# A change to a kernel

A Trainium2 kernel in Tile for eight cores. Each change is traced through the code before it is run; then its result is given, and at the end why.

## The inputs

From the reference program:

~~~python
kernel_name = 'mk_prb_d1_jaxref_r4_4adf6a'
~~~

The reference program's inputs, by name, type and shape, before any split over the cores:

~~~text
L0_attn_x: bfloat16 [1, 2048, 512]
L0_attn_x_q: bfloat16 [1, 1, 512]
L0_attn_x_k: bfloat16 [1, 1, 512]
L0_attn_x_v: bfloat16 [1, 1, 512]
L0_attn_Wq: bfloat16 [512, 512]
L0_attn_Wk: bfloat16 [512, 512]
L0_attn_Wv: bfloat16 [512, 512]
L0_attn_emb0: bfloat16 [1, 1, 512]
L0_attn_emb1: bfloat16 [1, 1, 512]
L0_ffn_Wr: bfloat16 [64, 512]
L0_ffn_router_bias: bfloat16 [64]
L0_ffn_affinity: bfloat16 [64, 4]
L0_ffn_te_W1: bfloat16 [256, 512]
L0_ffn_te_b1: bfloat16 [256]
L0_ffn_te_W2: bfloat16 [4, 256]
L0_ffn_te_b2: bfloat16 [4]
L0_ffn_Wg: bfloat16 [64, 512, 128]
L0_ffn_Wu: bfloat16 [64, 512, 128]
L0_ffn_Wd: bfloat16 [64, 128, 512]
L0_ffn_Sg: bfloat16 [2, 512, 512]
L0_ffn_Su: bfloat16 [2, 512, 512]
L0_ffn_Sd: bfloat16 [2, 512, 512]
~~~

## The kernel

This version passes the check below. Parts that the changes do not touch are left out, as marked.

~~~python
import numpy as np
import ml_dtypes
import concourse.bass as bass
from concourse import mybir
from concourse.kernels.custom_comms.mesh import (
    tile_mesh_allgather_device,
    tile_mesh_alltoall_device,
)
BF = mybir.dt.bfloat16
F32 = mybir.dt.float32
I32 = mybir.dt.int32
U32 = mybir.dt.uint32
ALU = mybir.AluOpType
ACTF = mybir.ActivationFunctionType
AX = mybir.AxisListType
ALL = [list(range(8))]
NT = 20
NTS = 16
CAP = 152
RH = 8 * CAP
NX = NT - 8
T = 2048
TH = 0.001
def input_shard_spec():
    return {"L0_attn_x": (None, ("core_a", "core_b", "hbm"), None)}
def kernel(tc, ins, outs):
# ... lines 27 to 32 left out
    rows = lambda a: np.tile(np.asarray(a, dtype=np.float64)[None, :], (128, 1))
# ... lines 34 to 46 left out
    def build(parts, dt):
        off, o = {}, 0
        for n, a in parts:
            off[n] = (o, a.shape[1])
            o += a.shape[1]
        return off, np.concatenate([a for _, a in parts], 1).astype(dt)
# ... lines 53 to 58 left out
    xn_own_d = nc.dram_tensor("xn_own_d", [256, 512], BF)
    ret_d = nc.dram_tensor("ret_d", [2 * RH, 512], BF)
    xn_all_d = ret_d[0:T, :]
    rcv_d = [nc.dram_tensor(f"rcv{i}_d", [RH + 16, 512], BF) for i in range(2)]
    from contextlib import ExitStack
    with ExitStack() as st:
        cst = st.enter_context(tc.tile_pool(name="cst", bufs=1))
        wk = st.enter_context(tc.tile_pool(name="wk", bufs=2))
        ps = st.enter_context(tc.tile_pool(name="ps", bufs=1, space=bass.MemoryType.PSUM))
        def ps1(tag, shape, dt=F32):
            return ps.tile(list(shape), dt, tag=tag, bufs=2 if tag in "Sgy" else 1, name="ps" + tag)
        def psS(shape=(128, 512), dt=F32):
            return ps1("S", shape, dt)
        turn = [0]
        def psR(shape=(128, 512), dt=F32):
            turn[0] += 1
            return ps1("Sg"[turn[0] % 2], shape, dt)
        ET = mybir.EngineType
        with tc.manual_schedule():
            def after(dma, ev):
                tc.add_manual_dep(getattr(dma, "ins", dma), getattr(ev, "ins", ev).name, mybir.DependencyInfo(mybir.DependencyClass.Sync, mybir.DependencyReason.DATA), reason="keep the DMA rings short")
            cbt = cst.tile(list(cb.shape), BF, name="cbt")
            cft = cst.tile(list(cf.shape), F32, name="cft")
            B = lambda n: cbt[:, offb[n][0]:offb[n][0] + offb[n][1]]
            C = lambda n: cft[:, offf[n][0]:offf[n][0] + offf[n][1]]
            xo = cst.tile([128, 2, 512], BF, name="xo")
            Wr_n = cst.tile([64, 512], BF, name="Wr_n")
            te1_n = cst.tile([128, 2, 512], BF, name="te1_n")
            te2_n = cst.tile([4, 256], BF, name="te2_n")
            aff = cst.tile([128, 64, 4], BF, name="aff")
            b1 = cst.tile([128, 2], BF, name="b1")
            b2 = cst.tile([128, 4], BF, name="b2")
            rb = cst.tile([128, 64], BF, name="rb")
            bef = cst.tile([1, 1024], BF, name="bef")
            ownm = cst.tile([128, 16], F32, name="ownm")
            mix = cst.tile([128, 3, 4], BF, name="mix")
            wn = {c: cst.tile([128, 4, 512], BF, name="wn" + c) for c in "qkv"}
            def load_wn(c):
                return nc.sync.dma_start(out=wn[c][:], in_=ins["L0_attn_W" + c][:, :].rearrange("(o p) d -> p o d", p=128))
# ... lines 98 to 109 left out
            kbt = cst.tile([65, T], BF, name="kbt")
            qb = cst.tile([65, T], BF, name="qb")
            va = cst.tile([128, 16, 65], BF, name="va")
            zero = cst.tile([128, 512], BF, name="zero")
# ... lines 114 to 118 left out
            warm = cst.tile([1, 2], F32, name="warm")
            nc.gpsimd.memset(warm[:], 0.0)
            nc.scalar.activation(warm[:, 0:1], warm[:, 0:1], ACTF.Gelu)
            bs = cst.tile([128, 2, 6], F32, name="bs")
            mv = cst.tile([128, 2, 2], F32, name="mv")
# ... lines 124 to 127 left out
            rs = cst.tile([128, 2], F32, name="rs")
            ve = cst.tile([128, 2], F32, name="ve")
            nc.vector.tensor_scalar(ve[:], mv[:, :, 1], 1e-5, None, op0=ALU.add)
            mh = cst.tile([128, 2], F32, name="mh")
            nc.gpsimd.memset(mh[:], -0.5)
            nc.gpsimd.tensor_tensor(rs[:], ve[:], mh[:], op=ALU.pow)
            xn = cst.tile([128, 2, 512], BF, name="xn")
            for i in range(2):
                nc.vector.tensor_scalar(xn[:, i, :], xo[:, i, :], mv[:, i, 0:1], rs[:, i:i + 1], op0=ALU.subtract, op1=ALU.mult)
            xT = cst.tile([128, 4, 256], BF, name="xT")
            pt = ps1("t", [128, 4, 256], BF)
            for k in range(4):
                for i in range(2):
                    nc.tensor.transpose(pt[:, k, i * 128:(i + 1) * 128], xo[:, i, k * 128:(k + 1) * 128], identb)
            nc.scalar.copy(xT[:], pt[:])
            pw = ps1("o", [128, 4, 64], BF)
            for k in range(4):
                nc.tensor.transpose(pw[:, k, :], Wr_n[:, k * 128:(k + 1) * 128], identb[0:64, 0:64])
            WrT = cst.tile([128, 4, 64], BF, name="WrT")
            nc.vector.tensor_copy(WrT[:], pw[:])
            te1T = cst.tile([128, 4, 256], BF, name="te1T")
            pt3 = psS((128, 4, 256), BF)
            for k in range(4):
                for o in range(2):
                    nc.tensor.transpose(pt3[:, k, o * 128:(o + 1) * 128], te1_n[:, o, k * 128:(k + 1) * 128], identb)
            nc.scalar.copy(te1T[:], pt3[:])
            pt4 = ps1("y", [128, 2, 4], BF)
            for o in range(2):
                nc.tensor.transpose(pt4[:, o, :], te2_n[:, o * 128:(o + 1) * 128], identb[0:4, 0:4])
            te2T = cst.tile([128, 2, 4], F32, name="te2T")
            nc.vector.tensor_copy(te2T[:], pt4[:])
            pm = ps1("y", [128, 8])
            for k in range(4):
                for i in range(2):
# ... lines 162 to 164 left out
            xms = cst.tile([128, 8], F32, name="xms")
            ev_xms = nc.vector.tensor_copy(xms[:], pm[:])
            xma = cst.tile([128, 8, 8], F32, name="xma")
# ... lines 168 to 173 left out
            emb = cst.tile([128, 2, 512], BF, name="emb")
            embh = cst.tile([128, 2, 64], BF, name="embh")
# ... lines 176 to 178 left out
            WgS = cst.tile([128, 2, 8, 4, 128], BF, name="WgS")
            WdS = cst.tile([128, 8, 512], BF, name="WdS")
            Sgu = cst.tile([128, 2, 2, 4, 512], BF, name="Sgu", tag="big0")
            Sg, Su = Sgu[:, 0], Sgu[:, 1]
            Sd = cst.tile([128, 2, 4, 512], BF, name="Sd")
            def load_w(w, h):
                nmn = ("Wg", "Wu")[w]
                return nc.sync.dma_start(out=WgS[:, w, h * 4:h * 4 + 4].rearrange("p e k f -> p e (k f)"), in_=ins["L0_ffn_" + nmn][bass.ds(pid * 8 + h * 4, 4), :, :].rearrange("e (p k) f -> p e (k f)", k=4))
            def load_d(h):
                return nc.sync.dma_start(out=WdS[:, h * 4:h * 4 + 4], in_=ins["L0_ffn_Wd"][bass.ds(pid * 8 + h * 4, 4), :, :].rearrange("e f d -> f e d"))
            def load_s(tl, nmn, i):
                return nc.sync.dma_start(out=tl[:, i], in_=ins["L0_ffn_" + nmn][i].rearrange("(k p) d -> p k d", p=128))
            tile_mesh_allgather_device(tc, xn_all_d, xn_own_d[:, :], replica_groups=ALL)
            load_s(Sg, "Sg", 0)
            xnT = cst.tile([128, 4, 257], BF, name="xnT")
# ... lines 194 to 198 left out
            mixf = cst.tile([128, 3, 4], F32, name="mixf")
            nc.vector.tensor_copy(mixf[:], mix[:])
            D = cst.tile([128, 4, 256], BF, name="D")
            inT = cst.tile([128, 3, 4, 256], BF, name="inT")
            def mixin(ci):
                for k in range(4):
                    nc.scalar.activation(inT[:, ci, k, :], D[:, k, :], ACTF.Copy, scale=mixf[:, ci, k:k + 1])
            def mixadd(ci):
                nc.vector.tensor_add(inT[:, ci, :, :], inT[:, ci, :, :], xnT[:, :, 1:257])
            wT = {c: cst.tile([128, 4, 512], BF, name=f"wT{c}") for c in "qkv"}
            def wtrans(c, hs=(0, 1), eng=None):
                for h in hs:
                    ptw = psR((128, 2, 512), BF)
                    for k in range(2):
                        for o in range(4):
                            nc.tensor.transpose(ptw[:, k, o * 128:(o + 1) * 128], wn[c][:, o, (2 * h + k) * 128:(2 * h + k + 1) * 128], identb)
                    (eng or nc.scalar.copy)(wT[c][:, 2 * h:2 * h + 2, :], ptw[:])
            pr = ps1("o", [128, 3, 64])
            for k in range(4):
                nc.tensor.matmul(pr[:, 2, :], B("ones"), WrT[:, k, :], start=(k == 0), stop=(k == 3))
# ... lines 219 to 221 left out
            cs = cst.tile([128, 64], F32, name="cs")
            nc.vector.tensor_copy(cs[:], pr[:, 2, :])
            Lraw = cst.tile([128, 2, 64], F32, name="Lraw")
            nm = cst.tile([128, 2], F32, name="nm")
            nc.vector.tensor_scalar(nm[:], mv[:, :, 0], -1.0, None, op0=ALU.mult)
            for i in range(2):
                tmp = wk.tile([128, 64], F32, name="tmpl")
                nc.vector.scalar_tensor_tensor(tmp[:], cs[:], nm[:, i:i + 1], pr[:, i, :], op0=ALU.mult, op1=ALU.add)
                nc.vector.tensor_scalar(Lraw[:, i, :], tmp[:], rs[:, i:i + 1], None, op0=ALU.mult)
            LBr = cst.tile([128, 2, 64], F32, name="LBr")
            bc2 = lambda ap: ap.unsqueeze(1).to_broadcast([128, 2, 64])
            nc.vector.tensor_tensor(LBr[:], Lraw[:], bc2(rb[:]), op=ALU.add)
            wtrans("q", (0,))
            xmT = cst.tile([128, 4], F32, name="xmT")
            nc.vector.tensor_reduce(out=xmT[:], in_=xma[:, :, 0:4].rearrange("p r k -> p k r"), axis=AX.X, op=ALU.add)
            xmh = cst.tile([128, 2, 4], BF, name="xmh")
            nc.vector.tensor_copy(xmh[:, 0, :], xmT[:])
            nc.vector.tensor_sub(xmh[:, 1, :], xmT[:], xmh[:, 0, :])
            prv = cst.tile([128, 4, 8], F32, name="prv")
# ... lines 241 to 243 left out
            nc.vector.tensor_sub(D[:], xnT[:, :, 0:256], xnT[:, :, 1:257])
            ph = ps1("t", [128, 2])
            for o in range(2):
                for k in range(4):
                    for w in range(2):
                        nc.tensor.matmul(ph[:, o:o + 1], te1T[:, k, o * 128:(o + 1) * 128], xmh[:, w, k:k + 1], start=(k == 0 and w == 0), stop=(k == 3 and w == 1))
            h1 = cst.tile([128, 2, 128], F32, name="h1")
            for o in range(2):
                nc.scalar.activation(h1[:, o, :], ph[:, o:o + 1].to_broadcast([128, 128]), ACTF.Gelu, bias=b1[:, o:o + 1], scale=1.0 / T)
            wtrans("q", (1,))
            pz = ps1("t", [128, 4])
            for o in range(2):
                nc.tensor.matmul(pz[:], h1[:, o, :], te2T[:, o, :], start=(o == 0), stop=(o == 1))
            nc.scalar.activation(warm[:, 1:2], warm[:, 1:2], ACTF.Exp)
            z = cst.tile([128, 4], F32, name="z")
            ev_z = nc.vector.tensor_add(z[:], pz[:], b2[:])
            zm = cst.tile([128, 4], F32, name="zm")
# ... lines 261 to 269 left out
            dom = cst.tile([128, 64], F32, name="dom")
            daf = cst.tile([128, 64, 4], F32, name="daf")
            nc.vector.tensor_tensor(daf[:], aff[:], z[:].unsqueeze(1).to_broadcast([128, 64, 4]), op=ALU.mult)
            nc.vector.tensor_reduce(out=dom[:], in_=daf[:], axis=AX.X, op=ALU.add)
            qks = cst.tile([128, 8, 256], BF, name="qks")
            qks4 = qks[:].rearrange("p (m two) t -> p two m t", two=2)
            def qk(ci, c, hs=None):
                for h in (range(2) if hs is None else hs):
                    pq = psR((128, 2, 256))
                    for m in range(2):
                        for k in range(4):
                            nc.tensor.matmul(pq[:, m, :], wT[c][:, k, (2 * h + m) * 128:(2 * h + m + 1) * 128], inT[:, ci, k, :], start=(k == 0), stop=(k == 3))
                    for two in range(2):
                        nc.scalar.copy(qks4[ci * 64:(ci + 1) * 64, two, 2 * h:2 * h + 2], pq[two * 64:(two + 1) * 64])
            LB = cst.tile([128, 2, 64], F32, name="LB")
            nc.vector.tensor_tensor(LB[:], LBr[:], bc2(dom[:]), op=ALU.add)
            v8 = cst.tile([128, 2, 8], F32, name="v8")
            rep = cst.tile([128, 2, 64], F32, name="rep")
# ... lines 288 to 292 left out
            M = cst.tile([128, 2, 64], BF, name="M")
            nc.vector.tensor_tensor(M[:], LB[:], rep[:], op=ALU.is_gt)
            pk = ps1("y", [128, 6, 64])
            for i in range(2):
                nc.tensor.matmul(pk[:, 0, :], B("ones"), M[:, i, :], start=(i == 0), stop=(i == 1))
            cown = cst.tile([1, 64], BF, name="cown")
            nc.scalar.copy(cown[:], pk[0:1, 0, :])
            mixadd(0)
            embm = cst.tile([128, 512], F32, name="embm")
            base = cst.tile([128, 2, 512], F32, name="base")
            cnt = cst.tile([1, 8, 64], BF, name="cnt")
# ... lines 304 to 308 left out
            nc.tensor.matmul(pk[:, 1, :], B("ustr"), M[:, 0, :], start=True, stop=True)
            nc.tensor.matmul(pk[:, 2, :], B("ones"), M[:, 0, :], start=True, stop=False)
            nc.tensor.matmul(pk[:, 2, :], B("ustr"), M[:, 1, :], start=False, stop=True)
            nc.tensor.matmul(pk[:, 3, :], B("ustr"), M[:, 1, :], start=True, stop=True)
            for i in range(2):
                nc.tensor.matmul(pk[:, 4 + i, :], B("ones"), M[:, i, :], start=True, stop=True)
            pb = ps1("t", [128, 2, 64])
            inc = cst.tile([128, 2, 64], BF, name="inc")
            Mf = M[:].rearrange("p i e -> p (i e)")
            incf = inc[:].rearrange("p i e -> p (i e)")
            nc.vector.tensor_tensor_scan(incf, B("rm64"), Mf, 0.0, op0=ALU.mult, op1=ALU.add)
            rk = cst.tile([128, 5, 64], F32, name="rk")
# ... lines 321 to 333 left out
            A = cst.tile([128, 8, 256], BF, name="A", tag="te1T")
            tile_mesh_alltoall_device(tc, A[:], qks[:], "R p S t -> S p R t", replica_groups=ALL)
            loc = cst.tile([128, 2, 64], F32, name="loc")
            nc.vector.tensor_tensor_scan(loc[:].rearrange("p i e -> p (i e)"), B("rm8"), rk[:, 3:5, :].rearrange("p i e -> p (i e)"), 0.0, op0=ALU.mult, op1=ALU.add)
            nc.vector.tensor_sub(loc[:], loc[:], rk[:, 3:5, :])
            Qp = cst.tile([128, 2, 64], F32, name="Qp")
            nc.vector.tensor_tensor(Qp[:], rk[:, 0:3:2, :], loc[:], op=ALU.add)
            nc.vector.tensor_scalar(Qp[:], Qp[:], 255.0, None, op0=ALU.min)
            def pick(dst, src):
                for i in range(2):
                    for j in range(4):
                        junk = wk.tile([128, 64], F32, name="junk", bufs=4)
                        nc.vector.scalar_tensor_tensor(junk[:], inc[:, i, :], float(j + 1), src[:, i, :], op0=ALU.is_equal, op1=ALU.mult, accum_out=dst[:, i * 4 + j:i * 4 + j + 1])
            w8 = lambda n, dt=F32: cst.tile([128, 8], dt, name=n)
            nti = cst.tile([128, 2, 64], I32, name="nti")
# ... lines 349 to 351 left out
            ntx = cst.tile([128, 64], F32, name="ntx")
            nc.vector.tensor_scalar(ntx[:], nti[:, 1, :], -1.0, 0.0, op0=ALU.add, op1=ALU.max)
            gr = cst.tile([128, 2, 64], F32, name="gr")
            nc.vector.tensor_tensor(gr[:], rk[:, 0:2, :], bc2(pb[:, 0, :]), op=ALU.add)
            Xi = cst.tile([128, 64], F32, name="Xi")
            nc.vector.tensor_tensor_scan(Xi[:], B("rm8")[:, 0:64], ntx[:], 0.0, op0=ALU.mult, op1=ALU.add)
            dd = cst.tile([128, 64], F32, name="dd")
# ... lines 359 to 361 left out
            tt = cst.tile([128, 2, 64], F32, name="tt")
# ... lines 363 to 369 left out
            pji = cst.tile([128, 4, 8], I32, name="pji")
# ... lines 371 to 374 left out
            hl = cst.tile([128, 3, 8], F32, name="hl")
# ... lines 376 to 379 left out
            hb = cst.tile([128, 2, 8], BF, name="hb")
            nc.vector.tensor_copy(hb[:], hl[:, 1:3, :])
            shg = cst.tile([128, 8, 256], BF, name="shg", tag="wTk")
            shu = cst.tile([128, 8, 2, 256], BF, name="shu")
            def shared_in(m):
                pg = psR((128, 2, 256))
                for w, tl in ((0, Sg), (1, Su)):
                    for k in range(4):
                        nc.tensor.matmul(pg[:, w, :], tl[:, m // 4, k, (m % 4) * 128:(m % 4 + 1) * 128], xnT[:, k, 1:257], start=(k == 0), stop=(k == 3))
                nc.scalar.activation(shg[:, m, :], pg[:, 0, :], ACTF.Tanh, scale=0.5)
                nc.scalar.copy(shu[:, m], pg[:])
            after(load_d(0), ev_hl)
            oh0 = cst.tile([128, 8, 128], BF, name="oh0", tag="xn")
            oh = cst.tile([128, 2, 8, 128], BF, name="oh")
            hoh = cst.tile([128, 8, 8 * NT], BF, name="hoh", tag="bef")
            ptb = ps1("o", [128, 2, 8 * NT])
            b8 = lambda ap, n: ap.unsqueeze(2).to_broadcast([128, 8, n])
            nc.vector.tensor_tensor(oh0[:], B("iota128").unsqueeze(1).to_broadcast([128, 8, 128]), b8(hb[:, 0, :], 128), op=ALU.is_equal)
            for c in range(5):
# ... lines 399 to 412 left out
            tb = cst.tile([128, 8, 2, NT], BF, name="tb")
            ev_tb = nc.vector.tensor_copy(tb[:].rearrange("p s w n -> p w s n"), ptb[:].rearrange("p w (s n) -> p w s n", s=8))
            rt = cst.tile([128, 8, 2, NT], BF, name="rt")
            tile_mesh_alltoall_device(tc, rt[:].rearrange("p r v n -> p r (v n)"), tb[:].rearrange("p s v n -> p s (v n)"), "R p S f -> S p R f", replica_groups=ALL)
            Af = A[:].rearrange("p r t -> p (r t)")
            hold = cst.tile([128, T], BF, name="hold", tag="wnq")
            up = cst.tile([128, T], BF, name="up", tag="wnk")
# ... lines 420 to 422 left out
            wn_ = lambda n, dt=F32: cst.tile([128, NT], dt, name=n)
            nz = cst.tile([128, 8, NT], F32, name="nz")
            ev_nz = nc.vector.scalar_tensor_tensor(nz[:], rt[:, :, 0, :], 0.0, C("src256").unsqueeze(2).to_broadcast([128, 8, NT]), op0=ALU.not_equal, op1=ALU.mult)
            so, s1, s2, ab = wn_("so"), wn_("s1"), wn_("s2"), wn_("ab")
            nc.vector.tensor_reduce(out=so[:], in_=nz[:].rearrange("p r n -> p n r"), axis=AX.X, op=ALU.add)
            nc.vector.tensor_reduce(out=s1[:], in_=rt[:, :, 0, :].rearrange("p r n -> p n r"), axis=AX.X, op=ALU.add)
            nc.vector.tensor_scalar(ab[:], s1[:], -1.0, 0.0, op0=ALU.add, op1=ALU.max)
            gidx, sidx = wn_("gidx", I32), wn_("sidx", I32)
            ev_g = nc.vector.tensor_tensor(gidx[:], ab[:], so[:], op=ALU.add)
            after(load_w(0, 1), ev_tb)
            load_w(1, 1)
            vs = cst.tile([128, 2, 512], BF, name="vs", tag="xT")
            for i in range(2):
                pv_ = psR()
                for k in range(4):
                    nc.tensor.matmul(pv_[:], inT[:, 2, k, i * 128:(i + 1) * 128], wT["v"][:, k, :], start=(k == 0), stop=(k == 3))
                nc.scalar.activation(vs[:, i, :], pv_[:], ACTF.Tanh, scale=0.5)
            xgs = []
            for s in range(NTS):
                xg = cst.tile([128, 512], BF, name=f"xg{s}")
                ev = nc.gpsimd.indirect_dma_start(out=xg[:], out_offset=None, in_=ret_d[:, :], in_offset=bass.IndirectOffsetOnAxis(ap=gidx[:, s:s + 1], axis=0))
                xgs.append(xg)
                if s == 2:
                    tile_mesh_alltoall_device(tc, va[:].rearrange("p (r i) f -> p r i f", i=2)[:, :, :, 0:64], vs[:], "R p i (S f) -> S p R i f", replica_groups=ALL)
                late = {2: lambda: load_s(Sg, "Sg", 1), 4: lambda: load_s(Su, "Su", 1), 6: lambda: load_d(1), 12: lambda: load_s(Sd, "Sd", 0), 14: lambda: load_s(Sd, "Sd", 1)}
                if s in late:
                    after(late[s](), ev)
            bits = cst.tile([128, T], BF, name="bits", tag="oh")
            for s in range(NTS, NT):
                xgs.append(cst.tile([128, 512], BF, name=f"xg{s}"))
            nc.vector.tensor_tensor_scan(bits[:], up[:], hold[:], -0.5, op0=ALU.max, op1=ALU.min)
            Xo = cst.tile([128, 8, 8], F32, name="Xo")
            Xow = w8("Xow")
            tec = cst.tile([128, NX, 8], F32, name="tec")
            tef = cst.tile([128, NX], F32, name="tef")
            xti = cst.tile([1, 1], I32, name="xti")
            tei = cst.tile([128, NX], I32, name="tei")
            def extra_experts():
                nc.vector.tensor_tensor(Xo[:], Xi[:].rearrange("p (c e) -> p e c", c=8), ownm[:, 0:8].unsqueeze(1).to_broadcast([128, 8, 8]), op=ALU.mult)
                nc.vector.tensor_reduce(out=Xow[:], in_=Xo[:], axis=AX.X, op=ALU.add)
                nc.vector.tensor_tensor(tec[:], C("iotx").unsqueeze(2).to_broadcast([128, NX, 8]), Xow[:].unsqueeze(1).to_broadcast([128, NX, 8]), op=ALU.is_ge)
                nc.vector.tensor_reduce(out=tef[:], in_=tec[:], axis=AX.X, op=ALU.add)
                nc.vector.tensor_scalar(xti[:], Xow[0:1, 7:8], float(NTS - 8), None, op0=ALU.is_gt)
                nc.vector.tensor_scalar(tei[:], tef[:], 7.0, None, op0=ALU.min)
            fst = {}
            def fT(s0, eng, mid=None):
                pair = (s0, s0 + 1)
                ptx = ps1("t", [128, 2, 4, 128], BF)
                xgT = [wk.tile([128, 4, 128], BF, name=f"xgT{b}", bufs=2) for b in range(2)]
                for b, s in enumerate(pair):
                    xgk = xgs[s][:].rearrange("s (p k) -> s k p", k=4)
                    for k in range(4):
                        nc.tensor.transpose(ptx[:, b, k, :], xgk[:, k, :], identb)
                    if mid:
                        eng(xgT[b][:], ptx[:, b])
                        if b == 0:
                            mid()
                if not mid:
                    for b in range(2):
                        eng(xgT[b][:], ptx[:, b])
                fst[s0] = xgT
            def fG(s0):
                pair = (s0, s0 + 1)
                xgT = fst[s0]
                pg = ps1("g", [128, 2, 2, 128])
                wdv = {}
                for b, s in enumerate(pair):
                    if s < 8:
                        wgv = lambda w, k: WgS[:, w, s, k, :]
                        wdv[s] = WdS[:, s, :]
                    else:
                        ev = xev[s - 8]
                        wgv = lambda w, k: WgS[:, w, bass.ds(ev, 1), k, :].rearrange("p a f -> p (a f)")
                        wdv[s] = WdS[:, bass.ds(ev, 1), :].rearrange("p a d -> p (a d)")
                    for w in range(2):
                        for k in range(4):
                            nc.tensor.matmul(pg[:, w, b, :], wgv(w, k), xgT[b][:, k, :], start=(k == 0), stop=(k == 3))
                th = wk.tile([128, 2, 128], F32, name="the", bufs=3)
                nc.scalar.activation(th[:], pg[:, 0], ACTF.Tanh, scale=0.5)
                fst[s0] = (pg, th, wdv)
            def fH(s0):
                pg, th, wdv = fst[s0]
                nc.vector.scalar_tensor_tensor(th[:], th[:], 1.0, pg[:, 0], op0=ALU.add, op1=ALU.mult)
                hT = wk.tile([128, 2, 128], BF, name="hT", bufs=3)
                nc.vector.tensor_tensor(hT[:], th[:], pg[:, 1], op=ALU.mult)
                fst[s0] = (hT, wdv)
            def fY(s0, eng):
                pair = (s0, s0 + 1)
                hT, wdv = fst[s0]
                py = [ps1("y", [128, 512]) for b in range(2)]
                ye = [wk.tile([128, 512], BF, name=f"ye{b}", bufs=3) for b in range(2)]
                for b, s in enumerate(pair):
                    nc.tensor.matmul(py[b][:], hT[:, b, :], wdv[s], start=True, stop=True)
                for b, s in enumerate(pair):
                    (nc.scalar.copy if b else eng)(ye[b][:], py[b][:])
                fst[s0] = ye
            def fS(s0):
                ye = fst[s0]
                for b, s in enumerate((s0, s0 + 1)):
                    ins_ = nc.gpsimd.indirect_dma_start(out=ret_d[:, :], out_offset=bass.IndirectOffsetOnAxis(ap=sidx[:, s:s + 1], axis=0), in_=ye[b][:], in_offset=None, bounds_check=2 * RH - 1, oob_is_err=False)
                    ins_ = getattr(ins_, "ins", ins_)
                    if s:
                        tc.declare_no_dep(ins_, group="ret", reason="the slots of different tiles return to different rows")
                    tc.add_to_no_dep_group("ret", ins_)
            qt = qb[:].rearrange("p (g b i q) -> p g b i q", g=2, b=4, i=2)
            atts = [cst.tile([128, 8, 64], BF, name=f"att{i}") for i in range(2)]
            def score(i, g, jt):
                b0 = max(0, -((8 * g + i - jt) // 2))
                w = 512 - b0 * 128
                diag = 8 * g + 2 * b0 + i == jt
                pS = psR() if i else psS()
                nc.tensor.matmul(pS[:, 0:w], kbt[:, jt * 128:(jt + 1) * 128], qt[:, g, b0:4, i, :], start=True, stop=not diag)
                if diag:
                    nc.tensor.matmul(pS[:, 0:128], identb, B("neg"), start=False, stop=True)
                Pt = wk.tile([128, 512], BF, name="Pt", bufs=5)
                nc.scalar.activation(Pt[:, 0:w], pS[:, 0:w], ACTF.Exp, scale=4.0)
                return Pt, b0 * 128, w
            def value(i, g, jt, po, sc):
                Pt, lo, w = sc
                nc.tensor.matmul(po[:, lo:512], va[:, jt, :], Pt[:, 0:w], start=(jt == 0), stop=(jt == 8 * g + 6 + i))
            def norm_a(po):
                oT = wk.tile([65, 512], BF, name="oT")
                nc.vector.tensor_copy(oT[:], po[:])
                return oT
            lastn = [None]
            def norm_b(i, g, oT):
                pot = psS((128, 4, 66), BF)
                for b in range(4):
                    nc.tensor.transpose(pot[:, b, 0:65], oT[:, b * 128:(b + 1) * 128], identb[0:65, 0:65])
                rd = wk.tile([128, 4], F32, name="rd")
                nc.vector.reciprocal(rd[:], pot[:, :, 64])
                nc.vector.tensor_scalar(rd[:], rd[:], 0.5, None, op0=ALU.mult)
                for b in range(4):
                    lastn[0] = nc.vector.scalar_tensor_tensor(atts[i][:, g * 4 + b, :], pot[:, b, 0:64], rd[:, b:b + 1], dE[:], op0=ALU.mult, op1=ALU.mult)
            def attention(i):
                pend, tail = [], []
                for _ in range(1):
                    for g in range(2):
                        po = ps1("o", [65, 512])
                        for jt in range(8 * g + 7 + i):
                            pend.append((i, g, jt, po, score(i, g, jt)))
# ... lines 564 to 580 left out
            units = [attention(i) for i in range(2)]
            def att_(n, i=0):
                for _ in range(n):
                    next(units[i], None)
            V_ = nc.vector.tensor_copy
            A_ = nc.scalar.copy
            hsT = cst.tile([128, 8, 256], BF, name="hsT", tag="wTq")
            def shared_h(m):
                nc.vector.scalar_tensor_tensor(hsT[:, m:m + 2, :], shg[:, m:m + 2, :], 1.0, shu[:, m:m + 2, 0, :], op0=ALU.add, op1=ALU.mult)
                nc.vector.tensor_tensor(hsT[:, m:m + 2, :], hsT[:, m:m + 2, :], shu[:, m:m + 2, 1, :], op=ALU.mult)
            shared_in(2)
            fT(0, A_, lambda: shared_in(3))
            nc.vector.tensor_copy(kbt[0:64, :], bits[64:128, :])
            nc.vector.tensor_copy(qb[0:64, :], bits[0:64, :])
            extra_experts()
            fG(0)
            fT(2, V_)
            fH(0)
            att_(1)
            fG(2)
            fT(4, V_)
            att_(1)
            fY(0, V_)
            xv = nc.values_load(xti[0:1, 0:1], engines=[ET.Pool], min_val=0, max_val=1)
            with tc.If(xv > 0):
# ... lines 606 to 609 left out
            neg_ = wn_("neg_")
            nc.vector.tensor_scalar(neg_[:], ab[:], 128.0, float(RH), op0=ALU.is_ge, op1=ALU.mult)
            nc.vector.tensor_add(s2[:], s2[:], neg_[:])
            pad_ = wn_("pad_")
            nc.vector.tensor_scalar(pad_[:], s1[:], 0.0, 100000.0, op0=ALU.is_equal, op1=ALU.mult)
            nc.vector.tensor_add(sidx[:], s2[:], pad_[:])
            fH(2)
            dE = cst.tile([128, 64], F32, name="dE")
            nc.vector.tensor_tensor(dE[:], embh[:, 1, :], embh[:, 0, :], op=ALU.subtract)
            am = cst.tile([128, 2], F32, name="am")
            amb = cst.tile([128, 512], I32, name="amb", tag="te1T")
            def bits_max():
                bi = bits[:].bitcast(I32)
                nc.vector.tensor_tensor(amb[:], bi[:, 0:512], bi[:, 512:1024], op=ALU.bitwise_or)
                for w in (256, 128):
                    nc.vector.tensor_tensor(amb[:, 0:w], amb[:, 0:w], amb[:, w:2 * w], op=ALU.bitwise_or)
                nc.vector.tensor_reduce(out=am[:, 1:2], in_=amb[:, 0:128].bitcast(BF), axis=AX.X, op=ALU.max, apply_absolute_value=True)
            hm = cst.tile([128, 2, 8], I32, name="hm")
            ovf = w8("ovf")
            def ovf_bits():
                nc.vector.tensor_scalar(hm[:, 0, :], pji[:, 1, :], 63, None, op0=ALU.bitwise_and)
                nc.vector.tensor_scalar(hm[:, 1, :], pji[:, 1, :], 6, None, op0=ALU.arith_shift_right)
                nc.vector.tensor_scalar(ovf[:], hm[:, 0, :], float(NT), None, op0=ALU.is_ge)
                nc.vector.tensor_tensor(ovf[:], ovf[:], ovq[:], op=ALU.max)
                nc.vector.tensor_scalar(ovf[:], ovf[:], 1.0, None, op0=ALU.min)
            L = cst.tile([128, 2, 64], F32, name="L")
            nmx = cst.tile([128, 2, 4], F32, name="nmx")
            E = cst.tile([128, 2, 64], F32, name="E")
            sE = cst.tile([128, 2, 64], F32, name="sE")
            wj = w8("wj")
            def weights_a():
                nc.vector.tensor_tensor(L[:], Lraw[:], bc2(dom[:]), op=ALU.add)
                nc.vector.tensor_reduce(out=nmx[:, :, 0], in_=L[:], axis=AX.X, op=ALU.max, negate=True)
                for i in range(2):
                    nc.scalar.activation(E[:, i, :], L[:, i, :], ACTF.Exp, bias=nmx[:, i, 0:1], accum_out=nmx[:, i, 1:2])
                    nc.vector.scalar_tensor_tensor(sE[:, i, :], E[:, i, :], 1.0, M[:, i, :], op0=ALU.mult, op1=ALU.mult, accum_out=nmx[:, i, 2:3])
            bad = cst.tile([128, 3], BF, name="bad")
            def bad_a():
                nc.vector.tensor_reduce(out=am[:, 0:1], in_=ovf[:], axis=AX.X, op=ALU.max)
                nc.vector.tensor_scalar(am[:, 1:2], am[:, 1:2], 0.5, 1.0, op0=ALU.is_le, op1=ALU.subtract)
                nc.vector.tensor_copy(bad[:, 0:1], am[:, 0:1])
                nc.vector.tensor_scalar(bad[:, 1:2], am[:, 1:2], -1.0, None, op0=ALU.mult)
                nc.vector.tensor_scalar(bad[:, 2:3], Xow[:, 7:8], float(NTS - 8), None, op0=ALU.is_gt)
            badi = cst.tile([1, 4], I32, name="badi")
            def bad_b():
                pbad = ps1("t", [1, 3])
                nc.tensor.matmul(pbad[:], B("ones")[:, 0:1], bad[:], start=True, stop=True)
                nc.vector.tensor_scalar(badi[:, 0:3], pbad[:], 0.0, None, op0=ALU.is_gt)
                with nc.allow_low_precision("flags"):
                    nc.vector.tensor_reduce(out=badi[:, 3:4], in_=pbad[:, 0:2], axis=AX.X, op=ALU.max)
            nov, rrow = w8("nov"), w8("rrow")
            rri = w8("rri", I32)
            dg = cst.tile([128, 8, 128], BF, name="dg", tag="xn")
            def weights_c():
                nc.vector.scalar_tensor_tensor(nmx[:, :, 3], nmx[:, :, 1], 1e-8, nmx[:, :, 2], op0=ALU.mult, op1=ALU.add)
                nc.vector.reciprocal(nmx[:, :, 3], nmx[:, :, 3])
                nc.vector.scalar_tensor_tensor(rrow[:], hm[:, 1, :], float(CAP), hl[:, 2, :], op0=ALU.mult, op1=ALU.add)
                nc.vector.tensor_scalar(nov[:], ovf[:], -1.0, 1.0, op0=ALU.mult, op1=ALU.add)
                for i in range(2):
                    nc.vector.scalar_tensor_tensor(wj[:, i * 4:i * 4 + 4], wj[:, i * 4:i * 4 + 4], nmx[:, i, 3:4], nov[:, i * 4:i * 4 + 4], op0=ALU.mult, op1=ALU.mult)
                nc.vector.scalar_tensor_tensor(rrow[:], ovf[:], 16384.0, rrow[:], op0=ALU.mult, op1=ALU.add)
                nc.vector.tensor_scalar(rri[:], rrow[:], float(RH), None, op0=ALU.min)
            def diag_w():
                for c in range(8):
                    nc.vector.tensor_scalar(dg[:, c, :], identb, wj[:, c:c + 1], None, op0=ALU.mult)
            def weights_b(i):
                for j in range(4):
                    junk = wk.tile([128, 64], F32, name="junk", bufs=4)
                    nc.vector.scalar_tensor_tensor(junk[:], inc[:, i, :], float(j + 1), sE[:, i, :], op0=ALU.is_equal, op1=ALU.mult, accum_out=wj[:, i * 4 + j:i * 4 + j + 1])
            ex = {
                1: lambda: shared_h(0),
                2: lambda: shared_h(2),
                3: lambda: weights_a(),
                4: lambda: (weights_b(0), shared_h(4)),
                5: lambda: (weights_b(1), bits_max()),
                6: lambda: (shared_h(6), bad_a()),
                7: lambda: bad_b(),
            }
            _, xev = nc.values_load_multi_w_load_instructions(tei[0:1, 0:NTS - 8], engines=[ET.PE], min_val=0, max_val=7, skip_runtime_bounds_check_because="tei counts the experts already passed, at least 0, and is clamped to 7")
            fS(0)
            ovf_bits()
            att_(1)
            shared_in(4)
            att_(1)
            for k in range(1, 8):
                s0 = 2 * k
                if k < 6:
                    fT(s0 + 4, V_)
                att_(1)
                ex[k]()
                if k < 7:
                    fG(s0 + 2)
                if k in (1, 2, 3):
                    shared_in(4 + k)
                else:
                    att_(1)
                fY(s0, V_)
                fS(s0)
                if k < 7:
                    fH(s0 + 2)
                att_(1)
            FIVE = [ET.PE, ET.Activation, ET.DVE, ET.SP, ET.Pool]
            bt = nc.values_load(badi[0:1, 2:3], engines=FIVE, min_val=0, max_val=1)
            with tc.If(bt > 0):
                _, xe2 = nc.values_load_multi_w_load_instructions(tei[0:1, NTS - 8:NX], engines=[ET.PE], min_val=0, max_val=7, skip_runtime_bounds_check_because="tei counts the experts already passed, at least 0, and is clamped to 7")
                xev = list(xev) + list(xe2)
                for s in range(NTS, NT, 2):
                    fT(s, V_)
                    fG(s)
                    fH(s)
                    fY(s, V_)
                    fS(s)
            pfs = {}
            def shared_mm(i, tag):
                pf = pfs[i] = ps1(tag, [128, 512])
                for m in range(8):
                    nc.tensor.matmul(pf[:], hsT[:, m, i * 128:(i + 1) * 128], Sd[:, m // 4, m % 4, :], start=(m == 0), stop=False)
            att_(1)
            shared_mm(0, "t")
            att_(100)
            bv = nc.values_load(badi[0:1, 3:4], engines=FIVE, min_val=0, max_val=128)
            with tc.If(bv > 0):
                bq = nc.values_load(badi[0:1, 1:2], engines=FIVE, min_val=0, max_val=1)
                with tc.If(bq > 0):
                    wm = cst.tile([128, 2, 4096], BF, name="wm", tag="big0")
                    mx = cst.tile([128, 4], F32, name="mx")
                    ml = cst.tile([128, 65], BF, name="ml")
                    nc.vector.memset(ml[:], 0.0)
                    nc.vector.memset(wm[:, 0, 0:1920], 0.0)
                    nc.vector.memset(wm[:, 0, 2048:4096], -30000.0)
                    nc.vector.memset(wm[:, 1, 0:1920], -30000.0)
                    nc.vector.memset(wm[:, 1, 2048:4096], 0.0)
                    nc.vector.tensor_copy(wm[:, 1, 1920:2048], B("neg"))
                    pS = psS()
                    nc.tensor.matmul(pS[:, 0:128], B("neg"), identb, start=True, stop=True)
                    nc.vector.tensor_copy(wm[:, 0, 1920:2048], pS[:, 0:128])
                    with tc.For_i(0, 16) as ft_:
                        for c in range(4):
                            pS = psS()
                            nc.tensor.matmul(pS[:], qb[0:64, bass.ds(ft_ * 128, 128)], kbt[0:64, c * 512:c * 512 + 512], start=True, stop=False)
                            nc.tensor.matmul(pS[:], identb, wm[:, 0, bass.ds((15 - ft_) * 128 + c * 512, 512)], start=False, stop=True)
                            nc.vector.tensor_reduce(out=mx[:, c:c + 1], in_=pS[:], axis=AX.X, op=ALU.max)
                        nc.vector.tensor_reduce(out=ml[:, 64:65], in_=mx[:], axis=AX.X, op=ALU.max, negate=True)
                        pS = psS()
                        nc.tensor.matmul(pS[0:65, 0:128], ml[:], identb, start=True, stop=True)
                        nc.vector.tensor_copy(qb[64:65, bass.ds(ft_ * 128, 128)], pS[64:65, 0:128])
                    pof = [ps1(n, [65, 512]) for n in "oy"]
                    for g in range(2):
                        nc.tensor.matmul(pof[g][:], va[:, 0, :], zero[:], start=True, stop=False)
                    with tc.For_i(0, 15) as fj:
                        for g in range(2):
                            pS = psS()
                            nc.tensor.matmul(pS[:], kbt[:, bass.ds(fj * 128, 128)], qt[:, g, :, 0, :], start=True, stop=False)
                            nc.tensor.matmul(pS[:], identb, wm[:, 1, bass.ds((8 * g + 15 - fj) * 128, 1024)].rearrange("p (b two q) -> p b two q", two=2, q=128)[:, :, 0, :], start=False, stop=True)
                            Pt = wk.tile([128, 512], BF, name="Pt", bufs=5)
                            nc.scalar.activation(Pt[:], pS[:], ACTF.Exp, scale=4.0)
                            nc.tensor.matmul(pof[g][:], va[:, bass.ds(fj, 1), :].rearrange("p a f -> p (a f)"), Pt[:], start=False, stop=False)
                    for g in range(2):
                        nc.tensor.matmul(pof[g][:], va[:, 0, :], zero[:], start=False, stop=True)
                        norm_b(0, g, norm_a(pof[g]))
                bo = nc.values_load(badi[0:1, 0:1], engines=FIVE, min_val=0, max_val=1)
                with tc.If(bo > 0):
                    fbt = cst.tile([128, 1792], BF, name="fbt", tag="wnq")
                    fw = fbt[:, 0:1024].rearrange("p (w k f) -> p w k f", w=2, k=4)
                    fd = fbt[:, 1024:1536]
                    fh = fbt[:, 1536:1792]
                    fL = cst.tile([128, 2, 64], F32, name="fL")
                    fE = cst.tile([128, 2, 64], F32, name="fE")
                    fn = cst.tile([128, 2, 4], F32, name="fn")
                    fo = cst.tile([128, 2, 64], F32, name="fo")
# ... lines 780 to 793 left out
                    ft = cst.tile([128, 256], F32, name="ft")
                    with tc.For_i(0, 64) as fe:
                        for w, nmn in ((0, "Wg"), (1, "Wu")):
                            nc.sync.dma_start(out=fw[:, w], in_=ins["L0_ffn_" + nmn][bass.ds(fe, 1), :, :].rearrange("e (k p) f -> p (e k) f", p=128))
                        nc.sync.dma_start(out=fd, in_=ins["L0_ffn_Wd"][bass.ds(fe, 1), :, :].rearrange("e f d -> f (e d)"))
                        pS = psS((128, 2, 256))
                        for w in range(2):
                            for k in range(4):
# ... lines 802 to 805 left out
                        for i in range(2):
                            pS = psS()
                            nc.tensor.matmul(pS[:], fh[:, i * 128:(i + 1) * 128], fd, start=True, stop=True)
                            nc.vector.scalar_tensor_tensor(base[:, i, :], pS[:], fE[:, i, bass.ds(fe, 1)], base[:, i, :], op0=ALU.mult, op1=ALU.add)
            weights_c()
            diag_w()
            atr = [cst.tile([128, 8, 64], BF, name=f"atr{i}") for i in range(2)]
            rgs = []
            rcv = [rcv_d[i][0:RH, :] for i in range(2)]
            def fetch(i):
                for c in range(4 * i, 4 * i + 4):
                    rg = cst.tile([128, 512], BF, name=f"rg{c}", tag=f"xg{c}")
                    nc.gpsimd.indirect_dma_start(out=rg[:], out_offset=None, in_=rcv_d[i][:, :], in_offset=bass.IndirectOffsetOnAxis(ap=rri[:, c:c + 1], axis=0))
                    rgs.append(rg)
            with tc.collective(replica_groups=ALL, shared_outs=rcv + [atr[0][:]], sems=3) as cc:
                back = lambda i: cc.remote_dma_broadcast_einops(rcv[i], ret_d[i * RH:(i + 1) * RH, :], remote_sem=cc.sems[i], rearrange="R (S q) d -> S (R q) d", sizes={"q": CAP})
                inc0 = back(0)
                inca = cc.remote_dma_broadcast_einops(atr[0][:], atts[0][:], remote_sem=cc.sems[2], rearrange="R P S F -> S P R F")
                inc1 = back(1)
                cc.wait_inc(cc.sems[0], inc0, acquire=[rcv[0]])
                fetch(0)
                cc.wait_inc(cc.sems[2], inca, acquire=[atr[0][:]])
                cc.wait_inc(cc.sems[1], inc1, acquire=[rcv[1]])
                fetch(1)
            ga = cst.tile([128, 2, 2, 8, 256], BF, name="ga", tag="big0")
            gv = [[ga[:, i, h] for h in range(2)] for i in range(2)]
            outv = out[0].rearrange("(r i p) d -> p i r d", p=128, i=2)
            ev_fin = [None]
            def base_add(i):
                nc.vector.tensor_add(base[:, i, :], base[:, i, :], atr[i][:].rearrange("p r f -> p (r f)"))
            def combine(i):
                pf = pfs[i]
                for j in range(4):
                    c = i * 4 + j
                    nc.tensor.matmul(pf[:], dg[:, c, :], rgs[c][:], start=False, stop=(j == 3))
                fin = cst.tile([128, 512], BF, name=f"fin{i}")
                ev_fin[0] = nc.vector.scalar_tensor_tensor(fin[:], pf[:], 0.5, base[:, i, :], op0=ALU.mult, op1=ALU.add)
                return fin
            def send(cc, i, fin):
                for h in range(2):
                    cc.remote_dma_broadcast_einops(gv[i][h], fin[:, h * 256:(h + 1) * 256], remote_sem=cc.sems[2 * i + h], repeat="R p d -> S p R d")
            def store(cc, i, h, ev=None):
                cc.wait_inc(cc.sems[2 * i + h], 16, acquire=[gv[i][h]])
                dma = nc.sync.dma_start(out=outv[:, i, :, h * 256:(h + 1) * 256], in_=gv[i][h])
                if ev is not None:
                    after(dma, ev)
            att_(8, 1)
            shared_mm(1, "y")
            base_add(0)
            att_(4, 1)
            fin0 = combine(0)
            att_(100, 1)
            with tc.collective(replica_groups=ALL, shared_outs=gv[0] + gv[1] + [atr[1][:]], sems=5) as cc:
                send(cc, 0, fin0)
                inc1 = cc.remote_dma_broadcast_einops(atr[1][:], atts[1][:], remote_sem=cc.sems[4], rearrange="R P S F -> S P R F")
                store(cc, 0, 0, lastn[0])
                cc.wait_inc(cc.sems[4], inc1, acquire=[atr[1][:]])
                base_add(1)
                fin1 = combine(1)
                send(cc, 1, fin1)
                store(cc, 0, 1, ev_fin[0])
                for h in range(2):
                    store(cc, 1, h)
~~~

## The check

Each version is built for the chip and then run in the instruction-level simulator with its race detector on. The run must end, and the outputs must be finite and agree with the reference within bounds. A version can fail by a data race, a semaphore race, a deadlock, NaN or inf, wrong values, a read of memory that it has not written, or a refusal by the build. The simulator fills memory that was never written with NaN and refuses most reads of bytes that still belong to an earlier tile. Tile gives a tile its slot at its first write; tiles of one tag take their slots in the order in which the code first writes them, while other ready work may be reordered; a deadlock over slots is found when the kernel is built.

## Change 1, to the kernel above

~~~diff
--- before.py
+++ after.py
@@ -652,7 +652,7 @@
                 nc.vector.tensor_scalar(bad[:, 2:3], Xow[:, 7:8], float(NTS - 8), None, op0=ALU.is_gt)
             badi = cst.tile([1, 4], I32, name="badi")
             def bad_b():
-                pbad = ps1("t", [1, 3])
+                pbad = psS((1, 3))
                 nc.tensor.matmul(pbad[:], B("ones")[:, 0:1], bad[:], start=True, stop=True)
                 nc.vector.tensor_scalar(badi[:, 0:3], pbad[:], 0.0, None, op0=ALU.is_gt)
                 with nc.allow_low_precision("flags"):
@@ -679,35 +679,48 @@
             ex = {
                 1: lambda: shared_h(0),
                 2: lambda: shared_h(2),
-                3: lambda: weights_a(),
-                4: lambda: (weights_b(0), shared_h(4)),
-                5: lambda: (weights_b(1), bits_max()),
-                6: lambda: (shared_h(6), bad_a()),
-                7: lambda: bad_b(),
+                3: lambda: (weights_a(), bits_max()),
+                4: lambda: shared_h(4),
+                5: lambda: shared_h(6),
             }
+            pfs = {}
+            def shared_mm(i, tag):
+                pf = pfs[i] = ps1(tag, [128, 512])
+                for m in range(8):
+                    nc.tensor.matmul(pf[:], hsT[:, m, i * 128:(i + 1) * 128], Sd[:, m // 4, m % 4, :], start=(m == 0), stop=False)
             _, xev = nc.values_load_multi_w_load_instructions(tei[0:1, 0:NTS - 8], engines=[ET.PE], min_val=0, max_val=7, skip_runtime_bounds_check_because="tei counts the experts already passed, at least 0, and is clamped to 7")
             fS(0)
             ovf_bits()
             att_(1)
             shared_in(4)
             att_(1)
-            for k in range(1, 8):
+            for k in range(1, 6):
                 s0 = 2 * k
-                if k < 6:
-                    fT(s0 + 4, V_)
+                fT(s0 + 4, V_)
                 att_(1)
                 ex[k]()
-                if k < 7:
-                    fG(s0 + 2)
+                fG(s0 + 2)
                 if k in (1, 2, 3):
                     shared_in(4 + k)
                 else:
                     att_(1)
                 fY(s0, V_)
                 fS(s0)
-                if k < 7:
-                    fH(s0 + 2)
+                fH(s0 + 2)
                 att_(1)
+            att_(1)
+            fG(14)
+            fH(14)
+            fY(12, V_)
+            fS(12)
+            att_(1)
+            fY(14, V_)
+            fS(14)
+            bad_a()
+            bad_b()
+            shared_mm(0, "t")
+            weights_b(0)
+            weights_b(1)
             FIVE = [ET.PE, ET.Activation, ET.DVE, ET.SP, ET.Pool]
             bt = nc.values_load(badi[0:1, 2:3], engines=FIVE, min_val=0, max_val=1)
             with tc.If(bt > 0):
@@ -719,13 +732,8 @@
                     fH(s)
                     fY(s, V_)
                     fS(s)
-            pfs = {}
-            def shared_mm(i, tag):
-                pf = pfs[i] = ps1(tag, [128, 512])
-                for m in range(8):
-                    nc.tensor.matmul(pf[:], hsT[:, m, i * 128:(i + 1) * 128], Sd[:, m // 4, m % 4, :], start=(m == 0), stop=False)
-            att_(1)
-            shared_mm(0, "t")
+            att_(5)
+            shared_mm(1, "y")
             att_(100)
             bv = nc.values_load(badi[0:1, 3:4], engines=FIVE, min_val=0, max_val=128)
             with tc.If(bv > 0):
@@ -849,10 +857,8 @@
                 dma = nc.sync.dma_start(out=outv[:, i, :, h * 256:(h + 1) * 256], in_=gv[i][h])
                 if ev is not None:
                     after(dma, ev)
-            att_(8, 1)
-            shared_mm(1, "y")
+            att_(14, 1)
             base_add(0)
-            att_(4, 1)
             fin0 = combine(0)
             att_(100, 1)
             with tc.collective(replica_groups=ALL, shared_outs=gv[0] + gv[1] + [atr[1][:]], sems=5) as cc:
~~~

### Trace

1. Hunks in order.
   - Hunk 1: `pbad` moves from PSUM tag "t" to tag "S" through `psS((1, 3))`.
   - Hunk 2a: `ex` loses entries 6 and 7. `bits_max` moves to k=3, `shared_h(6)` to k=5, and `weights_b`, `bad_a` and `bad_b` move behind the loop.
   - Hunk 2b: `pfs` and `shared_mm` are defined earlier, and the loop becomes `range(1, 6)` with an unrolled tail for slots 12 to 15.
   - Hunk 2c: `shared_mm(0, "t")` is issued before `bt = nc.values_load(...)`, so before `with tc.If(bt > 0)`.
   - Hunk 3: the old `shared_mm(0, "t")` after that If goes; `att_(5)` and `shared_mm(1, "y")` stand there, before `with tc.If(bv > 0)`.
   - Hunk 4: the late `shared_mm(1, "y")` goes, and `att_(8, 1)` plus `att_(4, 1)` become `att_(14, 1)` before `base_add(0)`.

2. PSUM budget. `ps1` gives `bufs=2 if tag in "Sgy" else 1`. Tags S, g and y have two slots each, and t and o have one each: 8 slots. The Trainium skill's page on PSUM gives 8 banks of 2 KiB per partition, so every bank is taken and there is no spare slot for "t".

3. Does `pbad` in "S" break anything? Its matmul writes `[1, 3]`, the output of `B("ones")[:, 0:1]` (one column) against `bad` `[128, 3]`, F32 in one bank. Its readers are the `tensor_scalar` and the `tensor_reduce` into `badi`, both in `bad_b`. After them the slot is free for the next score tile. The move closes there, because every reader is issued before the next statement.

4. Does the shorter loop lose or repeat a slot pair? Before the loop come fT(0), fG(0), fT(2), fH(0), fG(2), fT(4), fY(0), fH(2) and fS(0).
   - k=1: s0=2, fT(6), ex[1], fG(4), fY(2), fS(2), fH(4).
   - k=3: s0=6, fT(10), fG(8), fY(6), fS(6), fH(8).
   - k=5: s0=10, fT(14), ex[5], fG(12), fY(10), fS(10), fH(12).
   - Tail: fG(14), fH(14), fY(12), fS(12), fY(14), fS(14).

   Each pair from 0 to 14 runs T, G, H, Y, S once. `ex` is indexed only from 1 to 5 and has exactly those keys.

5. Do the ring buffers hold in the tail? `xgT` has 2 buffers per b. fT(14) takes the slot of pair 10, whose reads end in fG(10) at k=4, earlier in program order. `hT` and `the` have 3 buffers; with fH(14) before fY(12), two `hT` tiles are live, 12 and 14. For `pg` in tag "g", fG(14) comes after fH(12), the last reader of pair 12's `pg`. All of these are releases that earlier code supplies.

6. Are the moved reads written in time?
   - `bits_max` at k=3 reads `bits`, written by the scan before `extra_experts`, and writes `am[:, 1:2]`. `bad_a` reads that later and adds `am[:, 0:1]` from `ovf`, written by `ovf_bits()` before the loop.
   - `bad_a` also reads `Xow`, written in `extra_experts()`.
   - `weights_b` reads `sE` from `weights_a` at k=3 and writes `wj`, first read in `weights_c()` after both Ifs.
   - `shared_h(6)` at k=5 needs `shg` and `shu` 6 and 7, from `shared_in(6)` at k=2 and `shared_in(7)` at k=3. `shared_h(4)` at k=4 needs 4 and 5, from before the loop and from k=1.
   - `shared_mm(0, ...)` then finds `hsT[:, 0:8]` written, and `Sd` loaded by the `late` entries 12 and 14.

   `amb` takes tag "te1T" after `A`. `A` is consumed on the way to `bits`; the lines that make `up` and `hold` are partly left out, and nothing in the verdict rests on them.

7. How long does the tile of `shared_mm(0, "t")` live? It does `pf = pfs[i] = ps1(tag, [128, 512])`, which is 512 F32, one full bank, the only slot of "t". Its last matmul has `stop=False`, so the sum is left open. The next accesses are in `combine(0)`: `nc.tensor.matmul(pf[:], dg[:, c, :], rgs[c][:], start=False, stop=(j == 3))`, then `ev_fin[0] = ...(fin[:], pf[:], 0.5, ...)`. `combine(0)` stands far below, after both Ifs, after `weights_c`, and after the first collective that fills `rgs`. The slot is released only after that read.

8. Does anything ask for "t" between the two? The block directly after the new call is `with tc.If(bt > 0):`, with `for s in range(NTS, NT, 2): fT(s, V_)`. `fT` begins with `ptx = ps1("t", [128, 2, 4, 128], BF)`: 2·4·128·2 = 2048 bytes, one bank, tag "t", bufs=1. First trip s=16: the transposes into `ptx[:, 0, k, :]` are its first write and need the slot. `pfs[0]` holds it, and is the preceding "t" tile in code order.

9. Can another order save it? The wait of `ptx` is for the release of `pfs[0]`, which comes after `combine(0)`. `combine(0)` is in the program after the If. It reads `dg`, made by `diag_w`, and `rgs`, fetched from what the collective sends out of `ret_d`, and the If's own `fS(s)` writes `ret_d`. An If is scheduled as one unit, so its body cannot be interleaved with outer instructions. Tiles of one tag are first written in code order, so `ptx` cannot come before `pfs[0]` either. Hence the body waits for `combine(0)`, and `combine(0)` waits for the body: a cycle. Whether `bt` is 0 at run time does not matter, because the body is built either way. In the old text `shared_mm(0, "t")` stood below this block, so the last `ptx` was already copied to `xgT` when it took the bank.

10. Does the "y" move make a second cycle? `shared_mm(1, "y")` is now ahead of `If(bv > 0)`, where `pof` takes one "o" and one "y". "y" has two slots: one for `pfs[1]`, one for `pof[1]`, which `norm_a` reads inside the block. The `fY` calls in the bt block, with two `py` tiles each, stand before `shared_mm(1, "y")`, so they meet no held "y". The S tiles of the bv block are read on the spot. No cycle there.

11. Is the attention regrouping safe? `att_(100)` still drains unit 0 before the bv block, and `att_(100, 1)` drains unit 1 before the last collective. The generator's body is partly left out, so the exact yield points are unknown. They do not bear on step 9.

12. Weighing. The holding of tag "t" by `pfs[0]` across the bt block is certain on every schedule and is met when the slots are laid out, before any simulation. No other printed place gives a fault. The forecast is a deadlock over the single "t" slot, found at build time.

Verdict before the run: it deadlocks (chance of passing: 4 in 100).

### Result

The version deadlocked.

~~~text
concourse.bass_interp.DeadlockException: Deadlock detected!
Tile pst_1488 (needed by I-1478, BassTileConditionalBlock from kernel.py::726) is waiting for a slot of tag 't' of pool 'ps' (bufs=1); all of that tag's slots are held by pst_1439.
If the tiles on a line above must be live at the same time, raise bufs= for their tag or give some of them another tag.
Core 0, ins I-1587, InstMatmult from kernel.py::534 deadlocked waiting for instruction I-1478, BassTileConditionalBlock from kernel.py::726 to start in instruction I-1587
Core 0, ins I-1589, InstActivation from kernel.py::538 deadlocked waiting for instruction I-1587, InstMatmult from kernel.py::534 to complete in instruction I-1589
Core 0, ins I-1589, InstActivation from kernel.py::538 deadlocked waiting for instruction I-1478, BassTileConditionalBlock from kernel.py::726 to start in instruction I-1589
Core 0, ins I-1590, InstMatmult from kernel.py::542 deadlocked waiting for instruction I-1587, InstMatmult from kernel.py::534 to start in instruction I-1590
Core 0, ins I-1592, InstMatmult from kernel.py::534 deadlocked waiting for instruction I-1587, InstMatmult from kernel.py::534 to start in instruction I-1592
Core 0, ins I-1592, InstMatmult from kernel.py::534 deadlocked waiting for instruction I-1590, InstMatmult from kernel.py::542 to start in instruction I-1592
Core 0, ins I-1593, InstMatmult from kernel.py::536 deadlocked waiting for instruction I-1587, InstMatmult from kernel.py::534 to start in instruction I-1593
Core 0, ins I-1593, InstMatmult from kernel.py::536 deadlocked waiting for instruction I-1592, InstMatmult from kernel.py::534 to start in instruction I-1593
Core 0, ins I-1595, InstActivation from kernel.py::538 deadlocked waiting for instruction I-1592, InstMatmult from kernel.py::534 to complete in instruction I-1595
Core 0, ins I-1595, InstActivation from kernel.py::538 deadlocked waiting for instructi
~~~

## Trying a fix

Steps 7 to 9 found it: pst_1439 is `pfs[0]`, and pst_1488 is `ptx`, needed by block I-1478, line 726, `with tc.If(bt > 0):`. Lines 534 to 542 are later attention, queued behind; the message is cut. That block's `ptx` needs a bank of another tag.

~~~diff
--- before.py
+++ after.py
@@ -466,7 +466,7 @@
                 nc.vector.tensor_scalar(tei[:], tef[:], 7.0, None, op0=ALU.min)
             fst = {}
-            def fT(s0, eng, mid=None):
+            def fT(s0, eng, mid=None, tag="t"):
                 pair = (s0, s0 + 1)
-                ptx = ps1("t", [128, 2, 4, 128], BF)
+                ptx = ps1(tag, [128, 2, 4, 128], BF)
                 xgT = [wk.tile([128, 4, 128], BF, name=f"xgT{b}", bufs=2) for b in range(2)]
                 for b, s in enumerate(pair):
@@ -728,5 +728,5 @@
                 xev = list(xev) + list(xe2)
                 for s in range(NTS, NT, 2):
-                    fT(s, V_)
+                    fT(s, V_, tag="S")
                     fG(s)
                     fH(s)
~~~

Inside the block `ptx` now takes tag "S", whose two slots hold only score, transpose and flag tiles that are read at once; 2048 bytes still fill one bank, so the total stays 8. `pfs[0]` may keep "t" until `combine(0)`. In the bv block `pfs[1]` leaves one "y" slot, enough for `pof[1]`. The left-out lines of the attention generator and of the bo block remain the risk, a small one. Chance of passing: 87 in 100.

The patched version passed the check.

The pass confirms that no slot cycle is left and that the early `shared_mm(0, "t")` and `shared_mm(1, "y")` can stay. The patch cures the fault; inside the block `ptx` now shares two banks with the "S" tiles. The forecast's "only score, transpose and flag tiles" is false: `psR` also gives "S" to `shared_in` and others. The try also rested on left-out lines, those of the attention generator and of the bo block. The patched version was not run on a chip.

## Why change 1 failed

A Tile `If` is scheduled as one unit, so a slot that its body needs cannot wait for a release that comes after the block. The rule comes from Tile's slots and scheduling, as in step 9, and holds even if the branch is not taken. Before the change, order protected these lines: `shared_mm(0, "t")` stood below the block and took the bank after the block's last `ptx` was copied.

On a chip. The build stops while the instructions are being ordered, so no program exists and nothing reaches a chip.

The trace in hindsight. The forecast was right, for the right cause. Steps 7 to 9 decided it, and they hold.

Step 11 rests on the left-out body of `attention`. The "y" move of step 10 and the regrouping of step 11 were kept in the patched version, which passed.

To carry over. When a tile whose last use comes after a Tile `If` is moved ahead of that `If`, list every tag that the block's body allocates and check that no slot that the body needs is held until code after the block.
